# A change to a kernel

A Trainium2 kernel in raw Bass. Each change is traced through the code before it is run; then its result is given, and at the end why.

## The inputs

From the reference program:

~~~python
kernel_name = 'mk_gnn_resnorm_d2_gnn_r32_a4d7d7'
~~~

The reference program's inputs, by name, type and shape:

~~~text
x: float32 [3125, 256]
src: int32 [53125]
dst: int32 [53125]
edge_attr_3: float32 [53125, 3]
L0_gnn_W1: float32 [256, 256]
L0_gnn_a_src1: float32 [4, 64]
L0_gnn_a_dst1: float32 [4, 64]
L0_gnn_b1: float32 [256]
L0_gnn_W2: float32 [256, 256]
L0_gnn_a_src2: float32 [1, 256]
L0_gnn_a_dst2: float32 [1, 256]
L0_gnn_b2: float32 [256]
L1_gnn_W: float32 [256, 256]
L1_gnn_a_src: float32 [8, 32]
L1_gnn_a_dst: float32 [8, 32]
L1_gnn_edge_W: float32 [256, 3]
L1_gnn_edge_b: float32 [256]
L1_gnn_bias: float32 [256]
~~~

## The kernel

This version passes the check below. Parts that the changes do not touch are left out, as marked.

~~~python
from contextlib import ExitStack
import concourse.bass as bass
from concourse import mybir
F32 = mybir.dt.float32
I32 = mybir.dt.int32
BF16 = mybir.dt.bfloat16
ALU = mybir.AluOpType
ACT = mybir.ActivationFunctionType
AX = mybir.AxisListType
P = 128
N = 3125
D = 256
E = 53125
# ... lines 14 to 16 left out
TILES = -(-E // P)
SLOTS = TILES + BLOCKS - 1
B = 11
K = SLOTS // B
BPAD = 12
Q = SLOTS // 4
BIG = 1.0e30
RING = 3
# ... lines 25 to 36 left out
VMAX, RMAX = max(VALS), max(ROW)
# ... lines 38 to 44 left out
TROW = 4
# ... lines 46 to 49 left out
AT = (
    dict(tops2=1, links=3, finish=5, mask=6, scores=7, tops=10, hot=4, load=5,
         link=5, exp=7, weights=8, hotT=(3, 4), copy=8,
         endsT=2, cols=4, weightsT=7, hotP=(1, 2), adst=6, scoresT=9),
    dict(tops2=0, links=1, finish=5, mask=6, scores=7, tops=10, hot=3, load=8,
         link=2, exp=7, weights=7, hotT=(0, 1), copy=7,
         endsT=1, cols=4, weightsT=7, hotP=(0, 1), adst=5, scoresT=8),
    dict(tops2=0, links=2, finish=5, mask=10, scores=8, tops=10, hot=6, load=4,
         link=3, exp=6, weights=8, hotT=(2, 5), copy=9,
         endsT=1, cols=4, weightsT=7, hotP=(1, 4), adst=3, scoresT=9),
)
def faces(k):
# ... lines 62 to 64 left out
    return [(p, k + 3, i) for i, p in enumerate((0, 2, 4, 6, 8, 9))] if k + 3 < K else []
class Batch:
    def __init__(self, j, u):
        self.j, self.u = (j + u // RING), u % RING
        self.k = self.j * RING + self.u
    def after(self, n):
        return Batch(self.j, self.u + n)
def gat_kernel(nc, x, src, dst, edge_attr, w1, as1, ad1, b1, w2, as2, ad2, b2, w3, as3, ad3, edge_w, edge_b, b3, out):
    ctx = ExitStack()
    with ctx:
        def sb(name, shape, dt=F32):
            return ctx.enter_context(nc.sbuf_tensor(name, shape, dt))
# ... lines 77 to 84 left out
        chain_d = dram("chain_d", (2, SLOTS))
# ... lines 86 to 88 left out
        table = [dram(f"table{l}", (BLOCKS * P, ROW[l])) for l in range(3)]
        nodes = sb("nodes", [P, BLOCKS, D])
        sums = sb("sums", [P, BLOCKS * VMAX])
        late = sb("late", [P, (BLOCKS * 3 * D + RING * B * P) // 2])
        rows = sb("rows", [P, RING, B, RMAX])
        onehot = sb("onehot", [P, RING, B, P])
# ... lines 95 to 101 stand in the diff
        ntab = sb("ntab", [P, BLOCKS, 16])
        dtab = sb("dtab", [P, BLOCKS, 8])
        dtab3 = sb("dtab3", [P, BLOCKS, 3, 8], BF16)
        score = sb("score", [P, 2, 8 * B])
        adsum = sb("adsum", [P, 8 * B])
        scoreT = sb("scoreT", [8 * B, 2, P])
# ... lines 108 to 117 stand in the diff
        prod = sb("prod", [P, 2, 2 * D])
        dots = sb("dots", [P, RING, B, 8])
        wts = [sb(f"wts{l}", [P, 2, D + 2 * HEADS[l]]) for l in range(3)]
        bias = sb("bias", [P, 3, D])
        edgew3 = sb("edgew3", [30, D], BF16)
        ident = sb("ident", [P, P])
        identb = sb("identb", [P, P], BF16)
        pidx = sb("pidx", [P, 1])
        ones = sb("ones", [P, 1])
        eps = sb("eps", [P, 1])
        flat = rows[:, :, :, :].rearrange("p r s c -> p (r s c)")
        at = [0]
        def tile(*shape):
# ... lines 131 to 133 left out
            at[0] += n
            t = flat[:, at[0] - n:at[0]]
# ... lines 136 to 139 left out
        yin, yT, trow = tile(3, D), tile(3, 2, P), tile(4, RMAX)
# ... lines 141 to 152 left out
        attrT = lateb[0:30, BLOCKS * 3 * D:].rearrange("p (r f) -> p r f", r=RING)
# ... lines 154 to 156 left out
        def part(at, n, p=Q):
            return late[0:p, at:at + n]
# ... lines 159 to 182 left out
        tail_i = sums[0:1, 3300:3300 + 2 * P].bitcast(I32)
        tail_f = sums[0:1, 3600:3600 + 3 * P]
        car1 = sums[0:Q, 5700:6212].rearrange("p (c e) -> p c e", c=4)
        w3in = sums[:, 4000:4000 + 2 * D].rearrange("p (c n) -> p c n", c=2)
        wprod = sums[:, 4600:4600 + 2 * D].rearrange("p (c n) -> p c n", c=2)
        bank = [ctx.enter_context(nc.psum_tensor(f"bank{i}", [P, 512], F32)) for i in range(8)]
# ... lines 189 to 195 stand in the diff
        ps_hdst = [bank[i] for i in (6, 7)]
        ps_yT = [bank[i] for i in (3, 4)]
        ps_y = [bank[i] for i in (5, 6)]
        names = (
# ... lines 200 to 209 stand in the diff
            "h1 h2 h3 "
            "selfq selfz selfr selfm selfa e5 e6 e7 ex e8 "
            "self2 sum stat aggr std rst shf scl norm norm2").split()
        ev = {n: sem("ev_" + n) for n in names}
        s_passed = {}
        s_x = [sem(f"s_x{i}") for i in range(FULL // XPART)]
# ... lines 216 to 223 left out
        p_pool, p_dve, p_pe = sem("p_pool"), sem("p_dve"), sem("p_pe")
# ... lines 225 to 227 left out
        s_early = [[sem(f"s_early{l}_{u}") for u in range(RING)] for l in range(3)]
        s_meta = [[sem(f"s_meta{l}_{u}") for u in range(RING)] for l in range(3)]
        s_rows = [[sem(f"s_rows{l}_{u}") for u in range(RING)] for l in range(3)]
# ... lines 231 to 233 left out
        def need(eng, name, count):
            if isinstance(count, int) and count <= 0:
                return
            eng.wait_ge(ev[name], count + SEED)
        def need_apart(eng, *waits):
            for w, c in waits:
                if isinstance(w, str):
                    need(eng, w, c)
                else:
                    eng.wait_ge(w, c)
                if not isinstance(c, int):
                    eng.sem_inc(s_passed[eng], 1)
        def seeded(eng, which):
            for n in which.split():
                eng.sem_inc(ev[n], SEED)
        def done(inst, name):
            return inst.then_inc(ev[name], 1)
# ... lines 251 to 257 left out
            for u in range(TROW):
                eng.wait_ge(s_tab[l][u], 16 * len(range(u, BLOCKS, TROW)))
        def weighted(eng, l, k, s):
            e = OWNER[l][s]
            before = sum(K * len(OWN[i][e]) for i in range(l))
            need(eng, {"V": "mulv", "A": "mula", "P": "mulp"}[e],
# ... lines 264 to 269 stand in the diff
        def block_regs(eng, tag):
            return [[eng.alloc_register(f"{tag}{u}_{i}") for i in range(B)] for u in range(RING)]
        MARKS = {}
        block = ctx.enter_context(nc.Block())
        @block.vector
# ... lines 275 to 281 stand in the diff
            def ch(inst):
                step[0] += 1
                inst.then_inc(p_dve, 1)
                dve.wait_ge(p_dve, step[0])
                return step[0]
            def mark(name):
# ... lines 288 to 294 left out
            def products(l):
                H = HEADS[l]
                dve.wait_ge(s_avec[l], 32)
                for i in range(2):
                    ch(v.tensor_tensor(wprod, wts[l][:, :, 0:D],
                                       avec[:, 2 * l + i, :].unsqueeze(1).to_broadcast([P, 2, D]), ALU.mult))
                    ch(v.tensor_reduce(wts[l][:, :, D + i * H:D + (i + 1) * H],
                                       wprod.rearrange("p c (h n) -> p c h n", h=H), AX.X, ALU.add))
# ... lines 303 to 307 left out
            for b in range(1, BLOCKS):
                ch(v.tensor_scalar(dead, dst_allf, float(P * b), 0.0, ALU.is_lt, ALU.add,
# ... lines 310 to 312 left out
            dve.wait_ge(p_pool, 14)
# ... lines 314 to 319 left out
            ch(v.tensor_tensor(pos, pos, misc[0:BLOCKS - 1, 0:1], ALU.add))
# ... lines 321 to 324 left out
            ch(v.tensor_copy(blk[:, :], ps_T[0:1, 0:K * BPAD]))
# ... lines 326 to 329 left out
            ch(v.tensor_tensor(misc[0:Q, 16:20].bitcast(I32), misc[0:Q, 4:8], bcol, ALU.subtract))
# ... lines 331 to 388 left out
            def edge_parts():
                dve.wait_ge(s_got[2], 16 * 4)
                parts = [attr_p[:, i, :, :, :].rearrange("p c j e -> p (c j) e") for i in range(3)]
                left = attr_r.rearrange("p (n e) -> p n e", e=P)
# ... lines 393 to 418 left out
            for l in range(3):
                H, C, V, VV = HEADS[l], CH[l], COLS[l], VALS[l]
# ... lines 421 to 508 left out
                def hot(t, l=l):
# ... lines 510 to 515 left out
                    done(v.tensor_scalar(onehotT[:, t.u, :], locb[:, t.u, :], pidx[:, :], None, ALU.is_equal), "hot")
                def scores(t, l=l, H=H, VV=VV):
                    kk = l * K + t.k
                    n = 2 * H if SELF[l] else H
                    sc = score[:, 0, 0:H * B].rearrange("p (h s) -> p s h", h=H)
# ... lines 521 to 524 left out
                    done(v.tensor_reduce(ad, ps_e[:, AD:AD + 24 * B].rearrange("p (s i n) -> p s n i", s=B, i=3)[:, :, 0:n, :],
                                         AX.X, ALU.add), "sc1")
                    need(dve, "sc1", kk + 1)
                    dve.wait_ge(s_rows[l][t.u], (t.j + 1) * (16 * B))
                    if SELF[l]:
                        done(v.tensor_copy(score[:, 1, 0:H * B].rearrange("p (h s) -> p s h", h=H), ad[:, :, H:n]),
                             "sc2")
                        done(v.tensor_tensor(sc, rows[:, t.u, :, VV:VV + H], ad[:, :, 0:H], ALU.add), "sc3")
                    else:
                        done(v.tensor_tensor(sc, rows[:, t.u, :, VV:VV + H], ad[:, :, 0:H], ALU.add), "sc2")
                        need(dve, "dot", (t.k + 1) * G)
                        need(dve, "sc2", kk + 1)
                        done(v.tensor_tensor(sc, sc, dots[:, t.u, :, :], ALU.add), "sc3")
                    need(dve, "sc3", kk + 1)
                    s = score[:, 0, 0:H * B]
                    if SELF[l]:
                        need(dve, "sc2", kk + 1)
                    done(v.scalar_tensor_tensor(s, s, SLOPE, s, ALU.mult, ALU.max), "sc")
                def tops(t, l=l, H=H):
                    kk = l * K + t.k
                    R = H * B
                    need(dve, "scp", kk + 1)
                    dve.wait_ge(s_meta[l][t.u], (t.j + 1) * (16 * META[l]))
                    s0 = scoreT[0:R, 0, :]
                    if SELF[l]:
                        done(v.tensor_tensor(top[0:R, 0, :], s0, scoreT[0:R, 1, :], ALU.max), "top0")
                        need(dve, "top0", kk + 1)
                        s0 = top[0:R, 0, :]
                    done(v.tensor_tensor_scan(top[0:R, 1, :], flags[0:R, t.u, PEN_F, :], s0, -BIG,
                                              ALU.add, ALU.max), "topf")
                def tops2(t, l=l, H=H):
                    kk = l * K + t.k
                    R = H * B
                    need(dve, "topf", kk + 1)
                    need(dve, "endp", kk)
                    done(v.tensor_tensor_scan(top[0:R, 2, ::-1], flags[0:R, t.u, PEN_B, ::-1], top[0:R, 1, ::-1],
# ... lines 561 to 595 stand in the diff
                    need(dve, "col", kk + 1)
                    done(v.scalar_tensor_tensor(seg[0:R, :], flags[0:R, t.u, PEN_L, :], ps_col[0:R, 0:1],
                                                top[0:R, 2, :], ALU.add, ALU.max), "seg1")
                    need(dve, "seg1", kk + 1)
                    done(v.scalar_tensor_tensor(seg[0:R, :], flags[0:R, t.u, PEN_R, :], ps_col[0:R, 1:2],
                                                seg[0:R, :], ALU.add, ALU.max), "seg")
                    need(dve, "seg", kk + 1)
                    need(dve, "wp", kk)
                    n = 2 if SELF[l] else 1
                    done(v.tensor_tensor(expT[0:R, 0:n, :], scoreT[0:R, 0:n, :],
                                         seg[0:R, :].unsqueeze(1).to_broadcast([R, n, P]), ALU.subtract), "diff")
                def mask(t, l=l, H=H):
                    kk = l * K + t.k
                    R = H * B
                    need(dve, "exp", kk + 1)
                    done(v.tensor_tensor(expT[0:R, 1, :], expT[0:R, 1, :], flags[0:R, t.u, START, :], ALU.mult),
                         "mask")
                def rescale(t, left, l=l, H=H, V=V, VV=VV):
                    kk = l * K + t.k
                    if left > 1:
                        need(dve, "ad", kk + 2)
                    need(dve, "fac", kk + 1)
                    need(dve, "w", kk + 1)
                    need(dve, "add", kk * B)
                    b = dve.snap(regs[t.u][0], min_val=0, max_val=BLOCKS - 1)
                    s = sums[:, bass.ds(b * VV, VV)].rearrange("p (h c) -> p h c", h=H)
                    done(v.tensor_tensor(s, s, ps_e[:, FAC:FAC + H].unsqueeze(2).to_broadcast([P, H, V]), ALU.mult),
                         "resc")
                def mul(t, s, l=l, H=H, V=V):
# ... lines 625 to 628 left out
                    done(v.tensor_tensor(r, r, w.to_broadcast([P, H, n]), ALU.mult), "mulv")
                def add(t, s, l=l, VV=VV):
                    kk = l * K + t.k
                    b = dve.snap(regs[t.u][s], min_val=0, max_val=BLOCKS - 1)
                    a = sums[:, bass.ds(b * VV, VV)]
                    need(dve, "agg", kk * B + s + 1)
                    if s:
                        need(dve, "add", kk * B + s)
                    else:
                        need(dve, "resc", kk + 1)
                    done(v.tensor_tensor(a, a, sum_bank(l, t, s)[:, 0:VV], ALU.add), "add")
                def dot(t, i):
# ... lines 641 to 643 left out
                    need(dve, "enc", n + 1)
# ... lines 645 to 647 left out
                def dot2(t, i):
# ... lines 649 to 651 left out
                    done(v.tensor_reduce(dots[:, t.u, lo:hi, :].rearrange("p s h -> p (s h)"),
                                         prod[:, i % 2, 0:(hi - lo) * D].rearrange("p (g c) -> p g c", c=CH[2]),
                                         AX.X, ALU.add), "dot")
                def bias_add(b, l=l):
                    if b == 0:
                        need(dve, "yTp", (1 if l == 0 else 3) * BLOCKS)
                    done(v.tensor_tensor(nodes[:, b, :], nodes[:, b, :], bias[:, 1 if l == 0 else 2, :], ALU.add), "biased")
                def load(t):
                    dve.load(regs[t.u], blk[0:1, bass.ds(t.k * BPAD, B)])
                def period(t, left, l=l):
                    n1, n2, n3, n4 = (t.after(i) for i in (1, 2, 3, 4))
                    rescale(t, left)
                    if l == 2 and t.k == 0:
                        hot(n3)
                    plan = faces(t.k) if l == 2 else []
                    for s in range(B):
                        if left > 1:
                            if s == AT[l]["tops2"]:
# ... lines 670 to 676 stand in the diff
                                mask(n1)
                        if s + LEAD[l] in OWN[l]["V"]:
                            mul(t, s + LEAD[l])
                        if left > 1 and s + LEAD[l] - B in OWN[l]["V"]:
                            mul(n1, s + LEAD[l] - B)
                        if s == AT[l]["hot"]:
                            if l < 2 and left > 3:
                                hot(n3)
                            elif l == 2 and left > 4:
                                hot(n4)
                        if left > 1 and s == AT[l]["load"]:
                            load(n1)
                        now = [(k, i) for p, k, i in plan if p + 1 == s]
                        for k, i in now:
                            dot(Batch(k // RING, k % RING), i)
                        if left > 2:
                            if s == AT[l]["scores"]:
                                scores(n2)
                            if s == AT[l]["tops"]:
                                tops(n2)
                        add(t, s)
                        if left <= 2 and l != 1:
                            i = (2 - left) * B + s
                            bias_add(i)
                            if i + 2 * B < BLOCKS:
                                bias_add(i + 2 * B)
                        for k, i in now:
                            dot2(Batch(k // RING, k % RING), i)
                    for p, k, i in plan:
# ... lines 706 to 718 stand in the diff
                        dot(t, i)
                        dot2(t, i)
                hot(t0)
                if l == 0:
                    dve.wait_ge(s_flag, 16 * 5)
                    ch(v.memset(sums[:, :], 0.0))
# ... lines 725 to 731 stand in the diff
                else:
                    dots_of(t0, *range(G))
                    for f in (scores, tops, tops2):
# ... lines 735 to 741 stand in the diff
                for s in range(LEAD[l]):
                    if s in OWN[l]["V"]:
                        mul(t0, s)
                if l == 2:
                    dots_of(t1, 4, 5)
                scores(t1)
                tops(t1)
                if l:
                    dve.wait_ge(p_pool, 23 if l == 1 else 24)
                load(t0)
                batches(dve, period)
            def residual2(b):
                need(dve, "scl", b + 1)
                done(v.tensor_tensor(nodes[:, b, :], nodes[:, b, :], work[:, b % WORK, 0:D], ALU.add), "sum")
            need(dve, "add", 3 * K * B)
# ... lines 757 to 772 left out
        def _(sp):
            s_passed[sp] = sem("s_passed_sp")
            left = TILES * P - E
            last = TILES - left
            sp.wait_ge(p_pool, 1)
# ... lines 778 to 781 left out
            for i, a in enumerate((as1, ad1)):
                sp.dma_start(avec[:, i, :], a.rearrange("h c -> (h c)").partition_broadcast(P)).then_inc(s_avec[0], 16)
            sp.dma_start(dst_pad[0:E], dst).then_inc(s_dpad, 16)
            sp.wait_ge(p_pool, 4)
            sp.dma_start(dst_pad[E:].rearrange("(a n) -> a n", a=1), tail_i[:, 0:left]).then_inc(s_dpad, 16)
            sp.dma_start(src_pad[0:E], src).then_inc(s_pad, 16)
            sp.dma_start(src_pad[E:].rearrange("(a n) -> a n", a=1), tail_i[:, P:P + left]).then_inc(s_pad, 16)
            sp.dma_start(wts[1][:, :, 0:D], w2.rearrange("(c p) n -> p c n", p=P)).then_inc(s_w, 16)
            sp.dma_start(w3in, w3.rearrange("(c p) n -> p c n", p=P)).then_inc(s_w, 16)
            for l, pair in ((1, (as2, ad2)), (2, (as3, ad3))):
                for i, a in enumerate(pair):
# ... lines 793 to 795 left out
            sp.dma_start(attr_pad[3 * E:].rearrange("(a n) -> a n", a=1), tail_f[:, 0:3 * left]).then_inc(s_apad, 16)
# ... lines 797 to 805 left out
            for l in range(3):
                H = HEADS[l]
                def early(t, l=l):
                    if t.k >= RING:
                        need(sp, "hot", l * K + t.k - 2)
# ... lines 811 to 816 left out
                            sp.dma_start(attrT[9 * i:9 * i + 9, t.u, :], attrT_d[:, t.k * B * P:(t.k + 1) * B * P]
                                         ).then_inc(s_early[l][t.u], 16)
                def meta(t, l=l, H=H):
                    if t.k >= RING:
                        need(sp, "fac", l * K + t.k - 2)
                        need(sp, "mask" if SELF[l] else "diff", l * K + t.k - 2)
# ... lines 823 to 832 stand in the diff
                    sp.dma_start(table[l][b * P:(b + 1) * P, :], trow[:, u, 0:ROW[l]]).then_inc(s_tab[l][u], 16)
                def first_metas(l=l):
                    if l == 2:
                        sp.wait_ge(p_pool, 22)
                    for k in range(RING):
# ... lines 838 to 845 left out
                else:
                    need(sp, "add", l * K * B)
# ... lines 848 to 850 left out
                for k in range(RING, K):
                    early(Batch(k // RING, k % RING))
                    meta(Batch(k // RING, k % RING))
# ... lines 854 to 861 left out
            for b in range(BLOCKS):
                n = P if b < FULL else REST
                need(sp, "norm2", b + 1)
# ... lines 865 to 867 left out
        def _(pool):
            s_passed[pool] = sem("s_passed_pool")
            g = nc.gpsimd
            seeded(pool, "selfm selfa self2 h1 scl mulp")
            g.memset(dst_all, 100000).then_inc(p_pool, 1)
            g.memset(tail_i[:, 0:P], 100000).then_inc(p_pool, 1)
            g.memset(tail_i[:, P:2 * P], 0).then_inc(p_pool, 1)
            g.memset(tail_f[:, :], 0.0).then_inc(p_pool, 1)
            g.memset(nodes[:, FULL, :], 0.0).then_inc(p_pool, 1)
            g.memset(misc[:, 48:64], -2.0).then_inc(p_pool, 1)
            g.memset(ident[:, :], 0.0).then_inc(p_pool, 1)
            g.iota(iota[:, :], [[1, P]], base=0, channel_multiplier=0,
                   allow_small_or_imprecise_dtypes=True).then_inc(p_pool, 1)
            g.iota(siota, [[B, K], [1, BPAD]], base=0, channel_multiplier=0,
                   allow_small_or_imprecise_dtypes=True).then_inc(p_pool, 1)
            g.iota(siota2, [[1, SLOTS]], base=0, channel_multiplier=0,
                   allow_small_or_imprecise_dtypes=True).then_inc(p_pool, 1)
            g.iota(misc[:, 0:1], [[0, 1]], base=0, channel_multiplier=1,
                   allow_small_or_imprecise_dtypes=True).then_inc(p_pool, 1)
            g.iota(misc[:, 4:8], [[Q, 4]], base=0, channel_multiplier=1,
                   allow_small_or_imprecise_dtypes=True).then_inc(p_pool, 1)
            g.memset(eps[:, :], EPS)
            g.memset(ones[:, :], 1.0).then_inc(p_pool, 1)
            g.memset(dtab3[:, :, :, :], 0.0).then_inc(p_pool, 1)
            g.memset(wide_id, 0.0).then_inc(p_pool, 1)
            pool.wait_ge(p_pool, 15)
            g.affine_select(out=ident[:, :], in_=ident[:, :], compare_op=ALU.not_equal, fill=1.0, base=0,
                            pattern=[[-1, P]], channel_multiplier=1).then_inc(p_pool, 1)
            g.affine_select(out=wide_id[:, P:2 * P], in_=wide_id[:, P:2 * P], compare_op=ALU.not_equal, fill=1.0, base=0,
# ... lines 897 to 904 stand in the diff
            pool.wait_ge(s_apad, 32)
            tcol = misc[:, 16:20].bitcast(I32)
            def tiles(to, frm, got):
                for c in range(4):
                    g.indirect_dma_start(out=to(c), out_offset=None, in_=frm,
                                         in_offset=bass.IndirectOffsetOnAxis(ap=tcol[0:Q, c:c + 1], axis=0)
# ... lines 911 to 922 left out
            with nc.allow_non_contiguous_dma(reason="short runs, once"):
                g.dma_start(chain_d.rearrange("t (c q) -> q t c", c=4),
                            misc[0:Q, 40:48].rearrange("p (t c) -> p t c", t=2)).then_inc(s_flag, 16)
            pool.wait_ge(p_dve, MARKS["CARRY_DONE"])
            for i, v in enumerate((car, car1)):
                g.dma_start(carry_d[:, i, :].rearrange("(c q) e -> q c e", c=4), v).then_inc(s_flag, 16)
            pool.wait_ge(p_dve, MARKS["INDEX_DONE"])
            for l in range(3):
                base = l * BLOCKS
                if l == 1:
                    pool.wait_ge(s_flag, 16 * 5)
                    g.memset(attrT[:, :, :], 1.0).then_inc(p_pool, 1)
                    H, C, V = HEADS[0], COLS[0], CH[0]
                    def self_mul(b):
                        need(pool, "e5", b + 1 - WORK)
                        done(g.tensor_tensor(work[:, b % WORK, 0:D].rearrange("p (h c) -> p h c", h=H),
                                             selfs[0][:, b, :].rearrange("p (h c) -> p h c", h=H)[:, :, 0:V],
                                             qz[:, 0, b, 0:H].unsqueeze(2).to_broadcast([P, H, V]), ALU.mult), "selfm")
                    def self_add(b):
# ... lines 942 to 944 left out
                        done(g.tensor_tensor(t, t, a, ALU.add), "selfa")
# ... lines 946 to 948 left out
                if l == 2:
                    def self_mul2(b):
                        need(pool, "sum", b + 1 - WORK)
                        done(g.tensor_tensor(work[:, b % WORK, 0:D], selfs[1][:, b, 0:D],
                                             qz[:, 0, b, 0:1].to_broadcast([P, D]), ALU.mult), "selfm")
                    def self_add2(b):
                        need(pool, "selfm", BLOCKS + b + 1)
                        done(g.tensor_tensor(work[:, b % WORK, 0:D], work[:, b % WORK, 0:D],
                                             sums[:, b * VALS[1]:b * VALS[1] + D], ALU.add), "self2")
                    def split1(b):
                        need(pool, "tval", 2 * BLOCKS + b + 1)
                        need(pool, "h3", b - 2)
                        h_ = trow[:, b % 4, 0:VALS[2]].rearrange("p (h c) -> p h c", h=8)[:, :, 0:CH[2]]
                        done(g.tensor_tensor(hdiff[:, b % 3, :].rearrange("p (h c) -> p h c", h=8), h_,
                                             hnode3[:, b, 0, :].rearrange("p (h c) -> p h c", h=8), ALU.subtract), "h1")
# ... lines 964 to 966 left out
                if l:
                    need(pool, "selfz", l)
                    need(pool, "selfa" if l == 1 else "self2", BLOCKS)
                    g.memset(sums[:, :], 0.0).then_inc(p_pool, 1)
# ... lines 971 to 973 left out
                def gather(t, l=l):
                    old = not isinstance(t.j, int) or t.k >= RING
                    for lo, hi in GATHERS:
                        if old:
                            need_apart(pool, ("agg", (t.k + (l * K - 3)) * B + hi))
                        for s in range(lo, hi):
                            g.indirect_dma_start(out=rows[:, t.u, s, 0:ROW[l]], out_offset=None, in_=table[l],
                                                 in_offset=bass.IndirectOffsetOnAxis(ap=index_all[:, t.k * B + s:t.k * B + s + 1], axis=0)
                                                 ).then_inc(s_rows[l][t.u], 16)
                for k in range(RING):
                    gather(Batch(0, k))
                def mul(t, s, l=l):
# ... lines 986 to 990 left out
                    done(g.tensor_tensor(r, r, w.to_broadcast([P, H, n]), ALU.mult), "mulp")
                def period(t, left, l=l):
                    for s in OWN[l]["P"]:
                        mul(t, s)
                    if left > 3:
                        gather(t.after(3))
                batches(pool, period)
            def scale2(b):
                need(pool, "sum", BLOCKS + b + 1 - WORK)
                a = sums[:, b * VALS[2]:(b + 1) * VALS[2]].rearrange("p (h c) -> p h c", h=8)[:, :, 0:CH[2]]
                done(g.tensor_tensor(work[:, b % WORK, 0:D].rearrange("p (h c) -> p h c", h=8), a,
                                     qz[:, 2, b, :].unsqueeze(2).to_broadcast([P, 8, CH[2]]), ALU.mult), "scl")
# ... lines 1003 to 1006 left out
        def _(act):
# ... lines 1008 to 1012 left out
                                    ).then_inc(s_x[i], 16)
                if hi == FULL:
                    nc.scalar.dma_start(nodes[0:REST, FULL, :], x[FULL * P:N, :]).then_inc(s_x[i], 16)
            fetch(0)
            act.wait_ge(s_dst, 32)
# ... lines 1018 to 1024 stand in the diff
                def exponent(b):
                    need(act, "e7", b + 1)
                    need(act, "e8", b - 2)
                    done(a.activation(expo[:, b % 3, :], work3[:, b % 3, :], ACT.Exp), "ex")
                def turned(b, base=base):
                    need(act, "yp", base + b - 2)
                    need(act, "yTp", base + b + 1)
                    done(a.copy(yT[:, b % 3, :, :].rearrange("p c n -> p (c n)"), ps_yT[b % 2][:, 0:2 * P]), "yT")
                def store(b, l=l, H=H, C=C, V=V, base=base):
# ... lines 1034 to 1036 left out
                    row, y = trow[:, b % TROW, :], ps_y[b % 2]
                    a.copy(ntab[:, b, 0:2 * H], y[:, D:D + 2 * H])
                    if l == 2:
                        need(act, "h1", b - 3)
                        a.copy(hnode3[:, b, 0, :], y[:, 0:D])
                    a.copy(row[:, H * V:H * V + H], y[:, D:D + H])
                    done(a.copy(row[:, 0:H * V].rearrange("p (h c) -> p h c", h=H)[:, :, 0:C],
                                y[:, 0:D].rearrange("p (h c) -> p h c", h=H)), "tval")
                def deviation(blocks, first):
                    need(act, "aggr", first + blocks[-1] + 1)
                    done(a.activation(rstd[:, blocks[0]:blocks[-1] + 1], meanvar[:, blocks[0]:blocks[-1] + 1, 1],
                                      ACT.Sqrt, bias=eps[:, :]), "std")
                def split2(b):
                    need(act, "h1", b + 1)
                    done(a.copy(hnode3[:, b, 1, :], hdiff[:, b % 3, :]), "h2")
                act.wait_ge(p_pool, 14)
# ... lines 1053 to 1057 left out
                if l == 0:
# ... lines 1059 to 1065 left out
                    for i, b in enumerate((b1, b2, b3)):
# ... lines 1067 to 1072 left out
                def hotT(t, g, l=l):
# ... lines 1074 to 1077 left out
                    done(a.copy(onehot[:, t.u, lo:hi, :].rearrange("p s e -> p (s e)"),
                                ps_hotb[l][g][:, 0:(hi - lo) * P]), "hotT")
                def scores(t, l=l, H=H):
                    kk = l * K + t.k
                    n = 2 if SELF[l] else 1
                    need(act, "scT", kk + 1)
                    done(a.copy(scoreT[0:H * B, 0:n, :].rearrange("p a e -> p (a e)"),
                                ps_T[0:H * B, 0:n * P]), "scp")
                def link(t, l=l, H=H):
# ... lines 1087 to 1101 stand in the diff
                    need(act, "diff", kk + 1)
                    done(a.activation(expT[0:H * B, 0:n, :], expT[0:H * B, 0:n, :], ACT.Exp), "exp")
                def weights(t, l=l, H=H, V=V):
                    kk = l * K + t.k
                    need(act, "wp", kk + 1)
                    if SELF[l]:
                        a.copy(rows[:, t.u, :, 0:H * V].rearrange("p s (h c) -> p h s c", h=H)[:, :, :, V - 1],
                               ps_e[:, QT:QT + H * B].rearrange("p (h s) -> p h s", h=H))
                    done(a.copy(wgt[:, t.u, 0:H * B], ps_e[:, WT:WT + H * B]), "w")
                def mul(t, s, l=l, H=H, V=V):
                    need(act, "w", l * K + t.k + 1)
                    n = V - 1 if SELF[l] else V
                    for h in range(H):
                        r = rows[:, t.u, s, h * V:h * V + n]
                        i = a.activation(r, r, ACT.Copy, scale=wgt[:, t.u, h * B + s:h * B + s + 1])
                    done(i, "mula")
                def encode(t, i):
# ... lines 1119 to 1122 left out
                    done(a.activation(prod[:, i % 2, 0:w], ps_enc[:, 0:w], ACT.Relu), "enc")
                def period(t, left, l=l):
                    n1, n2 = t.after(1), t.after(2)
                    plan = faces(t.k) if l == 2 else []
                    for s in range(B):
                        if left > 1:
                            if s == AT[l]["link"]:
                                link(n1)
                                rescale(n1)
                            if s == AT[l]["exp"]:
                                expw(n1)
                            if s == AT[l]["weights"]:
                                weights(n1)
                        if left > 2 and s == AT[l]["copy"]:
                            scores(n2)
                        for p, k, i in plan:
                            if p == s:
                                encode(Batch(k // RING, k % RING), i)
                        if s + LEAD[l] in OWN[l]["A"]:
                            mul(t, s + LEAD[l])
                        if left > 1 and s + LEAD[l] - B in OWN[l]["A"]:
                            mul(n1, s + LEAD[l] - B)
                        if left > 2 and s in AT[l]["hotT"]:
                            hotT(n2, AT[l]["hotT"].index(s))
# ... lines 1147 to 1149 left out
                t0, t1 = Batch(0, 0), Batch(0, 1)
                if l < 2:
                    for t in (t0, t1):
                        for g in range(2):
                            hotT(t, g)
                    for f in (scores, link, rescale, expw, weights):
                        f(t0)
                else:
                    encodes(t0, *range(G))
                    scores(t0)
                    hotT(t0, 0)
# ... lines 1161 to 1178 left out
            for j in range(PAIRS + 1):
                if j < PAIRS:
                    deviation(twos[j], BLOCKS)
                for b in twos[j - 1] if j else ():
                    need(act, "shf", j)
                    done(a.activation(nodes[:, b, :], nodes[:, b, :], ACT.Identity, bias=shift[:, b:b + 1],
                                      scale=rstd[:, b:b + 1]), "norm2")
        @block.tensor
        def _(pe):
# ... lines 1188 to 1191 left out
            pe.wait_ge(p_pool, 21)
            def boundaries():
                pe.wait_ge(p_dve, MARKS["COUNT_DONE"])
                m.matmul(ps_e[0:BLOCKS - 1, 0:1], counts, ones[:, :], start=True, stop=True).then_inc(p_pe, 1)
            def slot_blocks():
                pe.wait_ge(p_dve, MARKS["GT_DONE"])
                m.matmul(ps_T[0:1, 0:K * BPAD], ones[0:BLOCKS - 1, :], slot_gt, start=True, stop=True).then_inc(p_pe, 1)
# ... lines 1199 to 1201 left out
            def turn_w3():
                pe.wait_ge(p_dve, MARKS["TILE_DONE"])
                pe.wait_ge(s_w, 32)
                for c in range(2):
                    for o in range(2):
                        m.transpose(bank[0][:, c * D + o * P:c * D + (o + 1) * P], w3in[:, o, c * P:(c + 1) * P],
                                    ident[:, :]).then_inc(p_pe, 1)
# ... lines 1209 to 1217 left out
            def sources():
                pe.wait_ge(p_dve, MARKS["SRC_DONE"])
                for c in range(4):
                    m.transpose(bank[7][:, c * Q:(c + 1) * Q], srcf[:, c, :], ident[0:Q, 0:Q]).then_inc(p_pe, 1)
            between = {6: boundaries, 7: slot_blocks, 10: turn_w3, 16: neighbours, 17: sources}
            for l in range(3):
                H, C, V, VV = HEADS[l], CH[l], COLS[l], VALS[l]
                base = l * BLOCKS
                def turn(b, l=l, base=base):
# ... lines 1227 to 1235 left out
                    need(pe, "yT", base + b - 1)
                    for c in range(2):
                        i = m.transpose(ps_yT[b % 2][:, c * P:(c + 1) * P], y[:, c * P:(c + 1) * P], ident[:, :])
                    done(i, "yTp")
                def project(b, l=l, H=H, base=base):
                    if l == 0 and b == 0:
                        pe.wait_ge(p_dve, MARKS["W0_DONE"])
                    need(pe, "yT", base + b + 1)
                    need(pe, "tval", base + b - 1)
                    for c in range(2):
                        i = m.matmul(ps_y[b % 2][:, 0:D + 2 * H], yT[:, b % 3, c, :], wts[l][:, c, :],
# ... lines 1247 to 1253 left out
                def hot(t, g, l=l):
                    kk = l * K + t.k
                    if g == 0:
                        need(pe, "hot", kk + 1)
                    need(pe, "hotT", 2 * kk + g - (1 if l < 2 else 0))
# ... lines 1259 to 1263 left out
                def adst(t, l=l, H=H):
                    kk = l * K + t.k
                    need(pe, "hot", kk + 1)
                    need(pe, "w", kk - 1)
                    need(pe, "resc", kk - 1)
                    need(pe, "sc1", kk)
                    for s in range(B):
                        b = pe.snap(regs[t.u][s], min_val=0, max_val=BLOCKS - 1)
                        r = m.matmul(ps_e[:, AD + s * 24:AD + (s + 1) * 24], onehotT[:, t.u, s * P:(s + 1) * P],
                                     dtab3[:, bass.ds(b, 1), :, :].rearrange("p a i n -> p (a i n)"),
                                     start=True, stop=True)
                    done(r, "ad")
                def scoresT(t, l=l, H=H):
                    kk = l * K + t.k
                    need_apart(pe, ("sc", kk + 1), ("diff", kk))
                    for i in range(2 if SELF[l] else 1):
                        r = m.transpose(ps_T[0:H * B, i * P:(i + 1) * P], score[:, i, 0:H * B], ident[:, :])
# ... lines 1281 to 1290 stand in the diff
                    need_apart(pe, ("link", kk + 1))
                    for i in range(2):
                        r = m.matmul(ps_col[0:H * B, i:i + 1], linkrow[0:1, i, 0:H * B], ones[0:1, :], start=True, stop=True)
                    done(r, "col")
                def factor(t, l=l, H=H):
                    kk = l * K + t.k
                    need(pe, "rscale", kk + 1)
                    need(pe, "resc", kk)
                    need(pe, "w", kk)
                    need(pe, "sc1", kk + 1)
                    m.matmul(ps_e[:, FAC:FAC + H], carry[:, t.u, :], scale[:, 0:H],
                             start=True, stop=True).then_inc(ev["fac"], 1)
                def weightsT(t, l=l, H=H):
                    kk = l * K + t.k
                    need_apart(pe, ("exp", kk + 1), ("w", kk))
                    m_ = m.transpose(ps_e[:, WT:WT + H * B], expT[0:H * B, 0, :], ident[0:H * B, 0:H * B])
                    if SELF[l]:
                        need_apart(pe, ("mask", kk + 1))
                        m_ = m.transpose(ps_e[:, QT:QT + H * B], expT[0:H * B, 1, :], ident[0:H * B, 0:H * B])
                    done(m_, "wp")
                def sum_slot(t, s, l=l, VV=VV):
                    i = (l * K + t.k) * B + s
                    if s == 0:
                        need(pe, "hotT", 2 * (l * K + t.k) + 2)
                    weighted(pe, l, t.k, s)
                    need(pe, "add", i + 1 - len(ps_sum[l]))
                    done(m.matmul(sum_bank(l, t, s)[:, 0:VV], onehot[:, t.u, s, :], rows[:, t.u, s, 0:VV],
                                  start=True, stop=True), "agg")
                def encode(t, i):
                    n = t.k * G + i
                    if i == 0:
                        pe.wait_ge(s_early[2][t.u], (t.j + 1) * 16 * EARLY[2])
                        need(pe, "hot", 2 * K + t.k + 1)
                    need(pe, "enc", n)
# ... lines 1325 to 1330 left out
                    for s in range(lo, hi):
                        b = pe.snap(regs[t.u][s], min_val=0, max_val=BLOCKS - 1)
                        for j in range(3):
                            r = m.matmul(ps_hdst[i % 2][:, (s - lo) * D:(s - lo + 1) * D],
                                         onehotT[:, t.u, s * P:(s + 1) * P],
                                         hnode3[:, bass.ds(b, 1), j, :].rearrange("p a f -> p (a f)"),
                                         start=(j == 0), stop=(j == 2))
                    done(r, "encp")
                def load(t):
                    pe.load(regs[t.u], blk[0:1, bass.ds(t.k * BPAD, B)])
                def small(t, s, left, l=l):
                    n1, n2 = t.after(1), t.after(2)
                    if left > 1:
                        if s == AT[l]["endsT"]:
                            endsT(n1)
                        if s == AT[l]["cols"]:
                            cols(n1)
                            factor(n1)
                        if s == AT[l]["weightsT"]:
                            weightsT(n1)
# ... lines 1351 to 1376 left out
                t0, t1, t2 = (Batch(0, k) for k in range(3))
# ... lines 1378 to 1433 left out
~~~

## The check

Each version is built for the chip and then run in the instruction-level simulator with its race detector on. The run must end, and the outputs must be finite and agree with the reference within bounds. A version can fail by a data race, a semaphore race, a deadlock, NaN or inf, wrong values, a read of memory that it has not written, or a refusal by the build. The simulator fills memory that was never written with NaN and refuses most reads of bytes that still belong to an earlier tile.

## Change 1, to the kernel above

~~~diff
--- before.py
+++ after.py
@@ -95,7 +95,7 @@
         onehotT = sb("onehotT", [P, RING, B * P], BF16)
         locb = sb("locb", [P, RING, B * P], BF16)
         flags = sb("flags", [8 * B, RING, 5, P])
-        chain = sb("chain", [1, RING, 2, 8, B + 1])
+        chain = sb("chain", [1, RING, 8 * (2 * B + 1)])
         carry = sb("carry", [2, RING, P])
         index_all = sb("index_all", [P, SLOTS], I32)
         blk = sb("blk", [1, K * BPAD], I32)
@@ -108,10 +108,9 @@
         top = sb("top", [8 * B, 3, P])
         seg = sb("seg", [8 * B, P])
         expT = sb("expT", [8 * B, 2, P])
-        ends = sb("ends", [1, 2, 8 * (B + 1)])
         runs = sb("runs", [1, 2, 8 * (B + 1)])
         linkrow = sb("linkrow", [1, 2, 8 * B])
-        newtop = sb("newtop", [1, 8])
+        rise = sb("rise", [1, 8])
         drop = sb("drop", [1, 8])
         scale = sb("scale", [2, 8])
         wgt = sb("wgt", [P, RING, 8 * B])
@@ -189,7 +188,7 @@
         ps_hot, ps_T, ps_e = bank[0], bank[1], bank[2]
         ps_hotb = [[bank[i][:, :].bitcast(BF16) for i in two] for two in ((0, 7), (0, 7), (0, 0))]
         AD, WT, QT, FAC = 0, 264, 352, 440
-        ps_row = ps_T[0:1, 256:256 + 2 * 8 * B]
+        ps_left, ps_right = ps_T[0:1, 256:256 + 8 * (B + 1)], ps_T[0:1, 352:352 + 8 * B]
         ps_col = ps_T[0:8 * B, 440:442]
         ps_sum = ([bank[i] for i in (3, 4, 5, 6)], [bank[i] for i in (3, 4, 5, 6)], [bank[i] for i in (3, 4)])
         ps_enc = bank[5]
@@ -200,10 +199,10 @@
             "hot hotp hotT "
             "ad sc1 sc2 sc3 sc "
             "scT scp top0 topf top "
-            "endp ends0 ends1 ends2 runl runr "
+            "endp runl runr "
             "link col seg1 seg "
-            "rnew rdrop rscale fac resc "
-            "diff exp mask wp w "
+            "rdrop rrise rscale fac resc "
+            "diff exp mask wp w fresh "
             "mulv mula mulp agg add "
             "facep encp enc prod dot "
             "yTp yT yp tval tad biased "
@@ -264,6 +263,10 @@
                  before + k * len(OWN[l][e]) + OWN[l][e].index(s) + 1)
         def sum_bank(l, t, s):
             return ps_sum[l][(t.k * B + s) % len(ps_sum[l])]
+        def links_left(t, H):
+            return chain[0:1, t.u, 0:H * (B + 1)]
+        def links_right(t, H):
+            return chain[0:1, t.u, 8 * (B + 1):8 * (B + 1) + H * B]
         def batches(eng, body):
             for k in range(K):
                 body(Batch(k // RING, k % RING), K - k)
@@ -275,7 +278,7 @@
         def _(dve):
             s_passed[dve] = sem("s_passed_dve")
             v = nc.vector
-            seeded(dve, "hot sc1 sc2 sc3 sc top0 topf top ends0 ends1 ends2 runl runr rnew rdrop seg1 seg diff mask "
+            seeded(dve, "hot sc1 sc2 sc3 sc top0 topf top runl runr fresh rdrop seg1 seg diff mask "
                         "resc mulv add prod dot tad biased h3 selfq selfz selfr e5 e6 e7 e8 sum stat aggr rst shf norm")
             regs = block_regs(dve, "blk_dve")
             step = [0]
@@ -561,35 +564,20 @@
                                               -BIG, ALU.add, ALU.max), "top")
                 def links(t, l=l, H=H):
                     kk = l * K + t.k
-                    R = H * (B + 1)
-                    e = [ends[0:1, i, 0:R].rearrange("p (h s) -> p h s", h=H) for i in range(2)]
-                    r = [ps_row[:, i * 8 * B:i * 8 * B + H * B].rearrange("p (h s) -> p h s", h=H) for i in range(2)]
-                    run = runs[0:1, 0, 0:R].rearrange("p (h s) -> p h s", h=H)
+                    R, R1 = H * B, H * (B + 1)
                     need(dve, "endp", kk + 1)
+                    need(dve, "link", kk)
                     need(dve, "rdrop", kk)
-                    done(v.tensor_copy(e[0][:, :, 1:], r[0]), "ends0")
-                    done(v.tensor_copy(e[1][:, :, 0:B], r[1]), "ends1")
-                    need(dve, "runl", kk)
-                    done(v.tensor_copy(e[0][:, :, 0:1], run[:, :, B:B + 1]), "ends2")
-                def links2(t, l=l, H=H):
-                    kk = l * K + t.k
-                    R = H * (B + 1)
-                    need(dve, "ends2", kk + 1)
-                    need(dve, "ends0", kk + 1)
-                    need(dve, "ends1", kk + 1)
-                    need(dve, "link", kk)
-                    pen = [chain[0:1, t.u, i, 0:H, :].rearrange("p h s -> p (h s)") for i in range(2)]
-                    done(v.tensor_tensor_scan(runs[0:1, 0, 0:R], pen[0], ends[0:1, 0, 0:R], -BIG,
+                    done(v.tensor_tensor_scan(runs[0:1, 0, 0:R1], links_left(t, H), ps_left[:, 0:R1], -BIG,
                                               ALU.add, ALU.max), "runl")
-                    done(v.tensor_tensor_scan(runs[0:1, 1, 0:R][:, ::-1], pen[1][:, ::-1], ends[0:1, 1, 0:R][:, ::-1],
-                                              -BIG, ALU.add, ALU.max), "runr")
+                    done(v.tensor_tensor_scan(runs[0:1, 1, 0:R][:, ::-1], links_right(t, H)[:, ::-1],
+                                              ps_right[:, 0:R][:, ::-1], -BIG, ALU.add, ALU.max), "runr")
+                    need(dve, "runl", kk + 1)
                     need(dve, "runr", kk + 1)
-                    c = ends[0:1, 0, 0:R].rearrange("p (h s) -> p h s", h=H)[:, :, 0]
-                    b = runs[0:1, 1, 0:R].rearrange("p (h s) -> p h s", h=H)[:, :, 0]
-                    done(v.tensor_tensor(newtop[0:1, 0:H], c, b, ALU.max), "rnew")
-                    need(dve, "rnew", kk + 1)
-                    need(dve, "rscale", kk)
-                    done(v.tensor_tensor(drop[0:1, 0:H], c, newtop[0:1, 0:H], ALU.subtract), "rdrop")
+                    need(dve, "rrise", kk)
+                    carried = runs[0:1, 0, 0:R1].rearrange("p (h s) -> p h s", h=H)[:, :, 0]
+                    found = runs[0:1, 1, 0:R].rearrange("p (h s) -> p h s", h=H)[:, :, 0]
+                    done(v.tensor_tensor(drop[0:1, 0:H], found, carried, ALU.subtract), "rdrop")
                 def finish_tops(t, l=l, H=H):
                     kk = l * K + t.k
                     R = H * B
@@ -670,7 +658,6 @@
                                 tops2(n1)
                             if s == AT[l]["links"]:
                                 links(n1)
-                                links2(n1)
                             if s == AT[l]["finish"]:
                                 finish_tops(n1)
                             if s == AT[l]["mask"] and SELF[l]:
@@ -706,13 +693,10 @@
                         if p == B - 1:
                             dots_of(Batch(k // RING, k % RING), i)
                 kk = l * K
-                run = runs[0:1, 0, 0:H * (B + 1)].rearrange("p (h s) -> p h s", h=H)
                 if l:
                     need(dve, "link", kk)
-                ch(v.memset(runs[:, :, :], -BIG))
-                if l:
                     need(dve, "rdrop", kk)
-                    ch(v.memset(ends[:, :, :], -BIG))
+                done(v.memset(runs[:, :, :], -BIG), "fresh")
                 t0, t1, t2 = (Batch(0, k) for k in range(3))
                 def dots_of(t, *groups):
                     for i in groups:
@@ -725,7 +709,7 @@
                 hot(t1)
                 hot(t2)
                 if l < 2:
-                    for f in (scores, tops, tops2, links, links2, finish_tops, mask):
+                    for f in (scores, tops, tops2, links, finish_tops, mask):
                         f(t0)
                     if l == 0:
                         edge_weights()
@@ -735,7 +719,6 @@
                         f(t0)
                     dots_of(t1, 0, 1)
                     links(t0)
-                    links2(t0)
                     dots_of(t1, 2)
                     finish_tops(t0)
                     dots_of(t1, 3)
@@ -823,10 +806,11 @@
                     for h in range(H):
                         sp.dma_start(flags[h * B:(h + 1) * B, t.u, :, :].rearrange("p t e -> p (t e)"),
                                      flags_d[bass.ds(t.k * B, B), :]).then_inc(s_meta[l][t.u], 16)
-                    for i, at in ((0, 1), (1, 0)):
-                        row = chain_d[i:i + 1, bass.ds(t.k * B, B)]
-                        sp.dma_start(chain[0:1, t.u, i, 0:H, at:at + B],
-                                     row.unsqueeze(1).to_broadcast([1, H, B])).then_inc(s_meta[l][t.u], 16)
+                    for i, to in enumerate((links_left(t, H).rearrange("p (h s) -> p h s", h=H)[:, :, 1:],
+                                            links_right(t, H).rearrange("p (h s) -> p h s", h=H)[:, :, 0:B - 1])):
+                        n = B - i
+                        sp.dma_start(to, chain_d[i:i + 1, bass.ds(t.k * B, n)].unsqueeze(1).to_broadcast([1, H, n])
+                                     ).then_inc(s_meta[l][t.u], 16)
                     sp.dma_start(carry[:, t.u, :], carry_d[bass.ds(t.k * B, 1), :, :].rearrange("a r e -> (a r) e")).then_inc(s_meta[l][t.u], 16)
                 def write(b, u, l=l):
                     need(sp, "tval", l * BLOCKS + b + 1)
@@ -897,8 +881,8 @@
                             pattern=[[-1, P]], channel_multiplier=1).then_inc(p_pool, 1)
             g.memset(carry[:, :, :], 1.0).then_inc(p_pool, 1)
             g.memset(scale[:, :], 1.0).then_inc(p_pool, 1)
-            g.memset(chain[:, :, :, :, :], -BIG).then_inc(p_pool, 1)
-            g.memset(ends[:, :, :], -BIG).then_inc(p_pool, 1)
+            g.memset(chain[:, :, :], -BIG).then_inc(p_pool, 1)
+            g.memset(linkrow[:, :, :], -BIG).then_inc(p_pool, 1)
             pool.wait_ge(p_dve, MARKS["TILE_DONE"])
             pool.wait_ge(s_dpad, 32)
             pool.wait_ge(s_pad, 32)
@@ -1018,7 +1002,7 @@
             act.wait_ge(s_w0, 16)
             act.wait_ge(p_pool, 5)
             fetch(1)
-            seeded(act, "link hotT scp rscale exp w mula enc yT tval ex h2 std norm2")
+            seeded(act, "link hotT scp rrise rscale exp w mula enc yT tval ex h2 std norm2")
             for l in range(3):
                 H, C, V = HEADS[l], CH[l], COLS[l]
                 base = l * BLOCKS
@@ -1087,15 +1071,18 @@
                     kk = l * K + t.k
                     need(act, "runr", kk + 1)
                     need(act, "col", kk)
-                    for i in range(2):
-                        r = a.copy(linkrow[0:1, i, 0:H * B].rearrange("p (h s) -> p h s", h=H),
-                                   runs[0:1, i, 0:H * (B + 1)].rearrange("p (h s) -> p h s", h=H)[:, :, i:i + B])
-                    done(r, "link")
+                    to = [linkrow[0:1, i, 0:H * B].rearrange("p (h s) -> p h s", h=H) for i in range(2)]
+                    a.copy(to[0], runs[0:1, 0, 0:H * (B + 1)].rearrange("p (h s) -> p h s", h=H)[:, :, 0:B])
+                    done(a.copy(to[1][:, :, 0:B - 1], runs[0:1, 1, 0:H * B].rearrange("p (h s) -> p h s", h=H)[:, :, 1:]),
+                         "link")
                 def rescale(t, l=l, H=H):
                     kk = l * K + t.k
                     need(act, "rdrop", kk + 1)
+                    need(act, "rscale", kk)
+                    done(a.activation(rise[0:1, 0:H], drop[0:1, 0:H], ACT.Relu), "rrise")
+                    need(act, "rrise", kk + 1)
                     need(act, "fac", kk)
-                    done(a.activation(scale[0:1, 0:H], drop[0:1, 0:H], ACT.Exp), "rscale")
+                    done(a.activation(scale[0:1, 0:H], rise[0:1, 0:H], ACT.Exp, scale=-1.0), "rscale")
                 def expw(t, l=l, H=H):
                     kk = l * K + t.k
                     n = 2 if SELF[l] else 1
@@ -1281,10 +1268,15 @@
                     done(r, "scT")
                 def endsT(t, l=l, H=H):
                     kk = l * K + t.k
-                    need_apart(pe, ("top", kk + 1))
-                    for i, e in enumerate((P - 1, 0)):
-                        r = m.transpose(ps_row[:, i * 8 * B:i * 8 * B + H * B], top[0:H * B, 2, e:e + 1],
-                                        ident[0:H * B, 0:H * B])
+                    need(pe, "runr", kk)
+                    need(pe, "fresh", l + 1)
+                    left = ps_left[:, 0:H * (B + 1)].rearrange("p (h s) -> p h s", h=H)
+                    m.matmul(left[:, :, 0], ones[0:1, :], runs[0:1, 0, 0:H * (B + 1)].rearrange(
+                        "p (h s) -> p h s", h=H)[:, :, B], start=True, stop=True)
+                    need(pe, "top", kk + 1)
+                    m.transpose(left[:, :, 1:], top[0:H * B, 2, P - 1:P],
+                                ident[0:H * B, 0:H * B])
+                    r = m.transpose(ps_right[:, 0:H * B], top[0:H * B, 2, 0:1], ident[0:H * B, 0:H * B])
                     done(r, "endp")
                 def cols(t, l=l, H=H):
                     kk = l * K + t.k
~~~

### Trace

1. The diff, in order.
- `chain` becomes [1, RING, 184]: left part 0..96, right part 96..184.
- `ends` and `newtop` go; `rise` comes.
- `ps_row` becomes `ps_left` (bank 1, columns 256..352) and `ps_right` (352..440). `ps_col` stays at 440..442.
- Semaphores: `ends0-2` and `rnew` go; `rrise` and `fresh` come.
- `links_left` and `links_right` are added. The DVE and ACT seed lists change.
- `links` scans straight from PSUM; `links2` goes, with its calls. `drop` is now found minus carried.
- The layer-start memset of `runs` signals `fresh` in place of `ch`.
- The `meta` DMAs write the new chain layout. The pool memsets `linkrow` in place of `ends`.
- ACT `link` copies 0:B on the left and 1: on the right. `rescale` gains a Relu.
- PE `endsT` gains a matmul ahead of its wait on `top`.

2. Layout, H = 8, B = 11. 8*(2B+1) = 184. The left part ends at 8*12 = 96; the right runs 96 + 88 = 184. PSUM: 256 + 96 = 352, 352 + 88 = 440. Nothing overlaps and nothing leaves the bank. SBUF does not grow noticeably. The DMA into `links_left` takes [:, :, 1:], 11 values per head, source n = 11; the right takes 0:B-1, 10 values, n = 10. The shapes agree.

3. Who writes the bytes that no DMA covers? Left column 0 of each head and right column 10 hold -BIG from `g.memset(chain[:, :, :], -BIG)`. The strides are 12 and 11 in every layer, so a change of H keeps those columns. `linkrow[0:1, 1, h*11+10]` is never copied by `link`; `g.memset(linkrow[:, :, :], -BIG)` fills it. Counting the pool's increments: wide_id is the 15th, the two selects 16 and 17, carry 18, scale 19, chain 20, linkrow 21. PE opens with `pe.wait_ge(p_pool, 21)`, and `link` depends on `runr`, hence on `endp` from PE. The memset is ordered.

4. Are the values the same? The left scan at column 0 gives max(-BIG + previous, carried), which is carried. The matmul with `ones[0:1, :]` brings `runs[..., B]`, the carried maximum, to `left[:, :, 0]`. The right scan, reversed, meets column 10 of each head first with penalty -BIG, which resets it. `linkrow` right for slot s takes the run at s+1, and slot 10 takes -BIG. Old scale: exp(c - max(c, b)); new: exp(-relu(b - c)). These are equal. For carried = -1e30 the rise is about 1e30 and the exp gives 0, so no infinity arises.

5. Operands. Each scan has one PSUM input and one SBUF input, which the Trainium skill's PSUM page permits to VectorE. The strided fp32 matmul and transpose outputs use 4-byte elements, so the paired-slot warning for narrow transposes does not apply. All groups are start=True with no accumulation, so clearing the bits harms nothing.

6. Semaphores. At l = 0, kk = 0, the `need` calls with count 0 return at once. `endsT` waits `fresh` l+1, so the memset is finished before PE reads `runs`. `links` waits `endp` kk+1, which follows PE's `fresh` wait, so the scan's write is after the memset too. `drop` is rewritten only after `rrise` kk; `rise` only after `rscale` kk. `runs` is rewritten after `link` kk and `rdrop` kk. `rrise` is seeded by ACT, `fresh` by DVE, each by the engine that increments it. No cycle appears: the matmul needs only the previous batch's `runr`.

7. Bank 1 needs following, because it holds the scores (columns 0..256), left, right and col. Its users per batch: PE `scoresT` writes 0..256; ACT `scores` reads them (`need(act, "scT", kk + 1)`, done "scp"); PE `endsT` writes; DVE `links` reads; PE `cols` writes; DVE seg1/seg read; then the next `scoresT`. The guards: `scoresT` waits `diff` kk, which comes after seg. `cols` waits `link`, which comes after `runr`. In the old `endsT`, `need_apart(pe, ("top", kk + 1))` came first: top follows topf, and topf waits `need(dve, "scp", kk + 1)`. So the old PE write came after ACT's read.

8. Does the new matmul keep that? Its waits are `need(pe, "runr", kk)` and `need(pe, "fresh", l + 1)`. Neither involves `scp` of batch kk. Take layer 0, batch 0: `runr` 0 returns, and `fresh` 1 was met by DVE before it ran `scores(t0)`, so before `sc` and `scoresT(t0)`. PE may therefore write bank 1, partition 0, while ACT copies `ps_T[0:H*B, 0:n*P]` out of bank 1, partitions 0 up. The columns are disjoint, but the skill's PSUM page says a write by TensorE and a read by ScalarE in one bank and quadrant collide, disjoint columns included, and that the hardware does not arbitrate.

9. Could another PE wait close it? The PE prologue between `scoresT(t0)` and `endsT(t0)` is left out. The printed helpers that could stand there wait on other things: `hot` on "hot" and "hotT", `adst` on "hot", "w" kk-1, "resc" kk-1, "sc1". In ACT's layer-0 prologue all the `hotT` calls for t0 and t1 precede `scores(t0)`, so they do not prove scp. None orders the read.

10. Middle trip, layer 0, period k, slot 2 (`endsT=2`), batch k+1. `sum_slot(k, 2)` waits add up to kB+2+1-4 = kB-1, the add of slot 9 in period k-1. DVE runs `tops(k+1)`, the one that waits scp, at slot 10, after that add. So add does not close it. `weighted` might, through a `mula` after ACT's copy at slot 8, if OWN gives ACT an early slot; OWN is left out. In layer 2 `sum_slot(k, 1)` with two banks waits add kB, which follows `tops` at slot 10, so that layer's steady state may be ordered if the sum is issued first. The first batch stays open either way.

11. The remaining bank 1 pairs: `links` reading both scans is finished before `cols` through runr and link; `scoresT` for the following batch comes after diff. ACT `scores` for n2 waits that scT. These close.

12. Weighing: values, layout, semaphores and initial fills hold. The one fault found is the carried-value matmul placed before the `top` wait, which was the only printed edge from ACT's score copy to PE's next write in bank 1. It should first show in layer 0's first batch as a PE write against a ScalarE read of one bank and quadrant. The forecast is a data race of the bank-conflict kind; the unseen prologue and OWN leave some chance of a pass.

Verdict before the run: it fails with a data race (chance of passing: 30 in 100).

### Result

The version failed with a data race.

~~~text
PsumBankConflict: PSUM bank conflict (core 0): Activation READ(bank1) and the earlier PE WRITE(bank1) both use PSUM bank 1, partitions 0-31, and nothing orders them: the earlier instruction is PE instruction #154 and engine Activation is only synchronized with PE instructions through #153.
Prior Instruction I-38420 :  PE Matmult wait:S[ev_fresh]>=5 out=[dt.float32@bank1_set+256:[[512, 1], [12, 4]]] in=[dt.float32@runs_set+11:[[192, 1], [12, 4]], dt.float32@ones_set:[[1, 1], [1, 1]]] start_tensor_calc=True stop_tensor_calc=True tile_size=(32, 32) tile_position=(0, 0) 
Current Instruction I-31483 : ACT TensorCopy wait:S[ev_scT]>=5 out=[dt.float32@scoreT_set:[[256, 44], [1, 256]]] in=[dt.float32@bank1_set:[[512, 44], [1, 256]]]  update:S[ev_scp]++1
~~~

## Trying a fix

Steps 7, 8 and 12 found it: PE #154 is the carried-value matmul at bank 1, column 256, held only by `ev_fresh>=5`. Activation's score copy, waiting `ev_scT>=5`, knows PE through #153. The matmul needs the `top` wait ahead of it, since `top` follows `scp`.

~~~diff
--- before.py
+++ after.py
@@ -1271,8 +1271,8 @@
                     need(pe, "runr", kk)
                     need(pe, "fresh", l + 1)
+                    need(pe, "top", kk + 1)
                     left = ps_left[:, 0:H * (B + 1)].rearrange("p (h s) -> p h s", h=H)
                     m.matmul(left[:, :, 0], ones[0:1, :], runs[0:1, 0, 0:H * (B + 1)].rearrange(
                         "p (h s) -> p h s", h=H)[:, :, B], start=True, stop=True)
-                    need(pe, "top", kk + 1)
                     m.transpose(left[:, :, 1:], top[0:H * B, 2, P - 1:P],
                                 ident[0:H * B, 0:H * B])
~~~

The chain `scp`, `topf`, `top` now puts ACT's read before every bank 1 write in `endsT`, in each layer and batch. The transposes already waited on `top`, and `top` needs only the previous batch's `endp`, so no cycle is added; no count or space changes. A fault hidden behind the first one remains possible, in the new scans or the `rise` chain, but their printed guards hold, so a pass is likely. Chance of passing: 87 in 100.

The patched version passed the check.

The run confirms that waiting on `top` before the matmul removes the conflict and that the check finds no second fault behind it; the patched version was not run on a chip. The patch cures it, giving up only the matmul's head start on `top`. The forecast's "`top` needs only the previous batch's `endp`" is false: `tops2` also has `need(dve, "topf", kk + 1)`, and `topf` needs `scp` and `s_meta`. No cycle follows.

## Why change 1 failed

The deciding rule comes from the message and the Trainium skill's PSUM page: two engines that use one bank and quadrant at the same time collide even at disjoint columns. Before the change, `need_apart(pe, ("top", kk + 1))` stood ahead of every write in `endsT`. On a chip this raises `PSUM_COLLISION` and can spoil the copied scores whenever the two overlap; how often they would overlap was not measured (not run).

The trace in hindsight. The forecast before the first run was right. Step 8 decided it, and step 12 placed the failure in layer 0's first batch, as the message does. The recount of PSUM columns (352, 440), the Pool increments (21), and the add count (kB-1, slot 9 of the previous period) agrees with the code. The result settles the doubt in step 9: nothing in the left-out PE prologue orders ACT's read. Step 10 rested on the unprinted `OWN` and on PE's slot order, and its steady-state remarks, like the one on layer 2, stay untested by this message. Step 6's "the matmul needs only the previous batch's `runr`" leaves out the matmul's wait on `fresh`; that wait makes no cycle either. The patched version passes, which bears out the judgment that the other guards hold as far as the check sees.

To carry over. When an instruction that reads or writes a PSUM bank is placed ahead of an existing wait, trace which reads and writes of that bank by other engines, at any column of the same quadrant, were ordered only through that wait.
